# Vector-engine ordering in the per-block attention loop of a hand-synchronised two-layer GNN kernel

A Trainium2 kernel in raw Bass, reviewed for correctness before it was run.

## The reference

~~~python
import numpy as np
import jax
import jax.numpy as jnp
def _softmax(x, axis=-1):
    return jax.nn.softmax(x, axis=axis)
def _gelu(x):
    return jax.nn.gelu(x, approximate=True)
def _silu(x):
    return jax.nn.silu(x)
def _sigmoid(x):
    return jax.nn.sigmoid(x)
def _layernorm(x, axis=-1, eps=1e-05):
    m = jnp.mean(x, axis=axis, keepdims=True)
    v = jnp.var(x, axis=axis, keepdims=True)
    return (x - m) / jnp.sqrt(v + eps)
def _scatter_add(tgt, idx, src, axis=0):
    return tgt.at[idx].add(src)
def _segment_sum(src, seg, n):
    return jax.ops.segment_sum(src, seg, n)
kernel_name = 'mk_gnn_preln_d2_gnn_r8_421809'
def setup_inputs(seed: int=0):
    np.random.seed(seed)
    _w = jnp.asarray
    def _rec_inputs():
        import jax
        import jax.numpy as jnp
        _gk = jax.random.key(seed)
        x = -0.0002117 + 1 * jax.random.normal(jax.random.fold_in(_gk, 1), (6250, 256), jnp.float32)
        src = jax.random.randint(jax.random.fold_in(_gk, 2), (200000,), 0, 6250, jnp.int32)
        dst = jax.random.randint(jax.random.fold_in(_gk, 3), (200000,), 0, 6250, jnp.int32)
        _o = jnp.argsort(dst, stable=True)
        src = src[_o]
        dst = dst[_o]
        return (x, src, dst)
    x, src, dst = _rec_inputs()
    def _L0_gnn_setup():
        import jax, jax.numpy as jnp
        import numpy as np
        N_NODES = 12500
        N_EDGES = 400000
        IN_F = 256
        OUT_F = 256
        NEG_SLOPE = 0.2
        key = jax.random.key(seed)
        ks = jax.random.split(key, 8)
        x = jax.random.normal(ks[0], (N_NODES, IN_F), dtype=jnp.float32)
        Wv = jax.random.normal(ks[1], (IN_F, OUT_F), dtype=jnp.float32) / np.sqrt(IN_F)
        bv = jnp.zeros((OUT_F,), dtype=jnp.float32)
        wq = jax.random.normal(ks[2], (OUT_F,), dtype=jnp.float32) / np.sqrt(OUT_F)
        bq = jnp.zeros((), dtype=jnp.float32)
        wk = jax.random.normal(ks[3], (OUT_F,), dtype=jnp.float32) / np.sqrt(OUT_F)
        bk = jnp.zeros((), dtype=jnp.float32)
        src = jax.random.randint(ks[4], (N_EDGES,), 0, N_NODES, dtype=jnp.int32)
        dst = jax.random.randint(ks[5], (N_EDGES,), 0, N_NODES, dtype=jnp.int32)
        return {'x': x, 'Wv': Wv, 'bv': bv, 'wq': wq, 'bq': bq, 'wk': wk, 'bk': bk, 'src': src, 'dst': dst}
    _L0_gnn_all = _L0_gnn_setup()
    _L0_gnn_in = {k: v for k, v in _L0_gnn_all.items() if k in ('Wv', 'bv', 'wq', 'bq', 'wk', 'bk')}
    del _L0_gnn_all
    def _L1_gnn_setup():
        import jax, jax.numpy as jnp
        import numpy as np
        N_NODES = 3125
        N_EDGES = 50000
        D = 256
        key = jax.random.key(seed)
        k1, k2, k3, k4, k5 = jax.random.split(key, 5)
        feat = jax.random.normal(k1, (N_NODES, D), dtype=jnp.float32)
        src = jax.random.randint(k2, (N_EDGES,), 0, N_NODES, dtype=jnp.int32)
        dst = jax.random.randint(k3, (N_EDGES,), 0, N_NODES, dtype=jnp.int32)
        a = float(np.sqrt(6.0 / (D + D)))
        W1 = jax.random.uniform(k4, (D, D), minval=-a, maxval=a, dtype=jnp.float32)
        W2 = jax.random.uniform(k5, (D, D), minval=-a, maxval=a, dtype=jnp.float32)
        b = jnp.zeros((D,), dtype=jnp.float32)
        return {'feat': feat, 'W1': W1, 'W2': W2, 'b': b, 'src': src, 'dst': dst}
    _L1_gnn_all = _L1_gnn_setup()
    _L1_gnn_in = {k: v for k, v in _L1_gnn_all.items() if k in ('W1', 'W2', 'b')}
    del _L1_gnn_all
    return {'x': x, 'src': src, 'dst': dst, 'L0_gnn_Wv': _L0_gnn_in['Wv'], 'L0_gnn_bv': _L0_gnn_in['bv'], 'L0_gnn_wq': _L0_gnn_in['wq'], 'L0_gnn_bq': _L0_gnn_in['bq'], 'L0_gnn_wk': _L0_gnn_in['wk'], 'L0_gnn_bk': _L0_gnn_in['bk'], 'L1_gnn_W1': _L1_gnn_in['W1'], 'L1_gnn_W2': _L1_gnn_in['W2'], 'L1_gnn_b': _L1_gnn_in['b']}
def reference(x, src, dst, L0_gnn_Wv, L0_gnn_bv, L0_gnn_wq, L0_gnn_bq, L0_gnn_wk, L0_gnn_bk, L1_gnn_W1, L1_gnn_W2, L1_gnn_b):
    import jax
    import jax.numpy as jnp
    def _L0_gnn_ref(x, Wv, bv, wq, bq, wk, bk, src, dst):
        import jax, jax.numpy as jnp
        import numpy as np
        N_NODES = 12500
        N_EDGES = 400000
        IN_F = 256
        OUT_F = 256
        NEG_SLOPE = 0.2
        n = x.shape[0]
        h = x @ Wv + bv
        q = h @ wq + bq
        k = h @ wk + bk
        e = q[src] + k[dst]
        c = jnp.where(e > 0, e, NEG_SLOPE * e)
        m = jax.ops.segment_max(c, dst, num_segments=n)
        ex = jnp.exp(c - m[dst])
        s = jax.ops.segment_sum(ex, dst, num_segments=n)
        attn = ex / s[dst]
        msg = h[src] * attn[:, None]
        out = jax.ops.segment_sum(msg, dst, num_segments=n)
        return out
    def _L1_gnn_ref(feat, W1, W2, b, src, dst):
        import jax, jax.numpy as jnp
        import numpy as np
        N_NODES = 3125
        N_EDGES = 50000
        D = 256
        n = feat.shape[0]
        ones = jnp.ones(src.shape[0], dtype=feat.dtype)
        out_deg = jnp.maximum(jax.ops.segment_sum(ones, src, num_segments=n), 1.0)
        in_cnt = jax.ops.segment_sum(ones, dst, num_segments=n)
        t1 = feat @ W1
        msg = t1[src] + feat[src] * feat[dst] @ W2
        scale = jnp.sqrt(out_deg[src]) * jnp.sqrt(out_deg[dst])
        msg = msg / scale[:, None]
        agg = jax.ops.segment_sum(msg, dst, num_segments=n)
        embed = jnp.where(in_cnt[:, None] > 0, t1 + agg, jnp.zeros_like(t1))
        embed = embed + b
        embed = jax.nn.leaky_relu(embed, negative_slope=0.01)
        norm = jnp.linalg.norm(embed, axis=1, keepdims=True)
        embed = embed / jnp.maximum(norm, 1e-12)
        return embed
    h = jnp.maximum(_layernorm(x, axis=-1), 0.0)
    x = x + _L0_gnn_ref(h, L0_gnn_Wv, L0_gnn_bv, L0_gnn_wq, L0_gnn_bq, L0_gnn_wk, L0_gnn_bk, src, dst)
    h = jnp.maximum(_layernorm(x, axis=-1), 0.0)
    x = x + _L1_gnn_ref(h, L1_gnn_W1, L1_gnn_W2, L1_gnn_b, src, dst)
    return x
_drawn_inputs = setup_inputs
def setup_inputs(seed=0):
    import zlib
    import numpy as np
    out = dict(_drawn_inputs(seed))
    spreads = {'L0_gnn_bv': (0.0, 0.1), 'L1_gnn_b': (0.0, 2.0)}
    factors = {'L0_gnn_wk': 2.81, 'L1_gnn_W2': 2.819}
    for name, (base, spread) in spreads.items():
        noise = np.random.default_rng([zlib.crc32(name.encode()), seed]).standard_normal(out[name].shape)
        drawn = base * np.exp(spread * noise) if base else spread * noise
        out[name] = jnp.asarray(drawn.astype(out[name].dtype))
    for name, factor in factors.items():
        out[name] = (out[name] * factor).astype(out[name].dtype)
    return out
~~~

## The kernel before

This version failed with a data race:

~~~text
RaceCondition: Single-core race (core 0)
WRITE(mcol) without proper synchronization with prior op READ(mcol) which is DVE instruction #495, but this WRITE is only synchronized with DVE instructions through #493.
Prior Instruction I-1154 : DVE TensorTensor out=[dt.float32@sm_set+6:[[12, 125], [1, 1]]] in=[dt.float32@mcol_set:R[DVE_tmp_1148][[50, 125], [1, 1]], dt.float32@sm_set+5:[[12, 125], [1, 1]]] op=AluOpType.subtract  update:S[corr_in]++1
Current Instruction I-1155 : DVE TensorCopy out=[dt.float32@mcol_set:R[DVE_tmp_1148][[50, 125], [1, 1]]] in=[dt.float32@sm_set+5:[[12, 125], [1, 1]]]  update:S[dve_c]++1
~~~

~~~python
import concourse.bass as bass
from concourse import mybir
from contextlib import ExitStack
N, D, E = 6250, 256, 200000
P = 125
NB = N // P
T = 34
TC = T // 2
WIN = T * 128
RMAX = -(-E // WIN)
TW = 264
ONE, QC, RS = D, D + 1, D
EC = E // P
SPL = 160
NS = E // SPL
HT = EC // NB
BIG = 1e28
NODST = 7000.0
MAGIC = 12582912.0
def gnn(nc, x, src, dst, Wv, bv, wq, bq, wk, bk, W1, W2, b1, out):
    f32, bf16, i32, u32, u8 = mybir.dt.float32, mybir.dt.bfloat16, mybir.dt.int32, mybir.dt.uint32, mybir.dt.uint8
    ALU, ACT, AX = mybir.AluOpType, mybir.ActivationFunctionType, mybir.AxisListType
    edges = nc.dram_tensor("edges", (E + WIN, 2), i32).ap()
    splits = nc.dram_tensor("splits", (NS,), f32).ap()
    startd = nc.dram_tensor("startd", (NB + 1,), f32).ap()
    wind = nc.dram_tensor("wind", (1, RMAX * NB), i32).ap()
    tab0 = nc.dram_tensor("tab0", (N, TW), f32).ap()
    tab1 = nc.dram_tensor("tab1", (N, TW), f32).ap()
    x1d = nc.dram_tensor("x1d", (N, D), f32).ap()
    ctx = ExitStack()
    with ctx:
        def sb(name, shape, dt=f32):
            return ctx.enter_context(nc.sbuf_tensor(name, shape, dt))
        def pb(name, shape, dt=f32):
            return ctx.enter_context(nc.psum_tensor(name, shape, dt))
        def sem(name):
            return ctx.enter_context(nc.semaphore(name))
        rows = [sb(f"rows{h}", [128, T, TW]) for h in range(2)]
        wts = [sb(f"wts{h}", [128, T, P]) for h in range(2)]
        acc = sb("acc", [P, NB, D + 1])
        edge = [sb(f"edge{h}", [128, T, 2], i32) for h in range(2)]
        ndl = [sb(f"ndl{h}", [128, T]) for h in range(2)]
        oh_lo_m = sb("oh_lo_m", [P, HT * P], bf16)
        oh_lo = oh_lo_m[:].rearrange("p (t s) -> p t s", s=P)
        oh_hi = sb("oh_hi", [P, HT, NB], bf16)
        src_lo = sb("src_lo", [P, EC], u8)
        src_hi = sb("src_hi", [P, EC], u8)
        slot_i = sb("slot_i", [128, 128], i32)
        slot = sb("slot", [128, 128])
        slot_b = sb("slot_b", [128, 128], bf16)
        part_i = sb("part_i", [128, 1], i32)
        part = sb("part", [128, 1])
        ident = sb("ident", [128, 128])
        ones = sb("ones", [128, 128])
        base_i = sb("base_i", [128, NB], i32)
        base = sb("base", [128, NB])
        thr = sb("thr", [128, 1])
        first = sb("first", [128, RMAX + 1])
        later = sb("later", [128, RMAX + 1])
        rstep_i = sb("rstep_i", [1, RMAX + 1], i32)
        rstep = sb("rstep", [1, RMAX + 1])
        Wv_s = sb("Wv_s", [128, 2, D])
        W1_s = sb("W1_s", [128, 2, D])
        W2_s = sb("W2_s", [128, 2, D])
        bv_s, wq_s, wk_s, b1_s = (sb(n, [P, D]) for n in ("bv_s", "wq_s", "wk_s", "b1_s"))
        bqk = sb("bqk", [P, 2])
        mv = sb("mv", [P, NB, 2])
        rstd = sb("rstd", [P, NB])
        nmr = sb("nmr", [P, NB])
        rstd1 = sb("rstd1", [P, NB])
        nmr1 = sb("nmr1", [P, NB])
        kcol = sb("kcol", [P, NB])
        mcol = sb("mcol", [P, NB])
        outdeg = sb("outdeg", [P, NB])
        sod = sb("sod", [P, NB])
        rso = sb("rso", [P, NB])
        filled = sb("filled", [P, NB])
        stats = sb("stats", [P, NB, 6])
        hn = [sb(f"hn{h}", [P, D]) for h in range(2)]
        hT = [sb(f"hT{h}", [128, 4, P]) for h in range(2)]
        trow = [sb(f"trow{h}", [P, TW]) for h in range(2)]
        junk = sb("junk", [P, D])
        xt = [sb(f"xt{h}", [P, D]) for h in range(2)]
        x1t = [sb(f"x1t{h}", [P, D]) for h in range(2)]
        U, F = x1t, hn
        y = [sb(f"y{h}", [P, D]) for h in range(2)]
        qm = sb("qm", [128, 3, P])
        dk = sb("dk", [P, P])
        dm = sb("dm", [P, P])
        sm = sb("sm", [P, 12])
        spl_s = sb("spl_s", [P, EC // SPL])
        cnt = sb("cnt", [NB + 1, 6])
        chunk = sb("chunk", [NB + 1, SPL], i32)
        chunk_f = sb("chunk_f", [NB + 1, SPL])
        chunk_i = sb("chunk_i", [NB + 1, 1], u32)
        st_row = sb("st_row", [1, NB + 1])
        gap = sb("gap", [1, NB])
        rnd_f = sb("rnd_f", [1, RMAX + 4])
        rnd = sb("rnd", [1, 1], i32)
        padi = sb("padi", [128, T, 2], i32)
        win = wts[1][0:1, :, :].rearrange("p a b -> p (a b)")[:, 0:RMAX * NB].bitcast(i32)
        spl_b = oh_lo_m[0:NB + 1, 0:2 * NS].bitcast(f32)
        srcs = wts[0][0:P, :, :].rearrange("p a b -> p (a b)")[:, 0:EC].bitcast(i32)
        dsts = wts[0][0:P, :, :].rearrange("p a b -> p (a b)")[:, EC:2 * EC].bitcast(i32)
        pairs = wts[1][0:P, :, :].rearrange("p a b -> p (a b)")[:, 0:2 * EC].bitcast(i32) \
            .rearrange("p (e c) -> p e c", c=2)
        tmp_hi = rows[0][0:P, :, :].rearrange("p a b -> p (a b)")[:, T * TW - EC:T * TW]
        tmp_lo = rows[1][0:P, :, :].rearrange("p a b -> p (a b)")[:, T * TW - EC:T * TW]
        XH = NB // 2
        xs = [rows[h][0:P, :, :].rearrange("p a b -> p (a b)")[:, 0:XH * D]
              .rearrange("p (t d) -> p t d", d=D) for h in range(2)]
        ps_q = pb("ps_q", [128, 512])
        ps_b = pb("ps_b", [128, 2, 256])
        ps_h = pb("ps_h", [128, 512])
        ps_a = [pb(f"ps_a{h}", [128, 512]) for h in range(2)]
        ps_t = pb("ps_t", [128, 4, 128])
        ps_o = pb("ps_o", [128, 512])
        names = """edges_in consts_in x_in0 x_in1 xhalf iotas dve_iota pairs_made pairs_out pads_made split_made
            split_out split_in chunk_at chunk_in start_made start_out start_in windows_made windows_out lohi
            pre_std pre_rstd pre_scaled hn_made hn_T hT_made h_ps h_row pre_tab
            edge_in0 edge_in1 ndl_made0 ndl_made1 sq_made0 sq_made1 got00 got01 got10 got11
            used00 used01 used10 used11 half_max qT_made dk_made dm_made kb_made mb_made
            e_made0 e_made1 w_made0 w_made1 corr_in corr_made acc_made0 acc_made1
            oh_made hist_ps hist_made x_in_l0 x_in_l1 x1_made0 x1_made1 std1_in std1_made
            scaled1 f_made0 f_made1 f_out0 f_out1 x1_out0 x1_out1 deg_made sod_made rs_made rs_out
            eq_made x1_in0 x1_in1 f2_made0 f2_made1 up_made upT_made upT_copied o_ps o_read ss_made norm_made
            y_out0 y_out1 y_made0 y_made1 settled dve_c pool_c""".split()
        S = {n: sem(n) for n in names}
        def flat(t):
            return t.rearrange("p a b -> p (a b)")
        def over_tiles(col, n, w):
            return col.unsqueeze(1).to_broadcast([col.shape[0], n, w])
        def over_slots(col, n, w):
            return col.unsqueeze(2).to_broadcast([col.shape[0], n, w])
        def settle(eng):
            eng.sem_inc(S["settled"], 1)
        def rounds(eng):
            return eng.value_load(rnd[0:1, 0:1], min_val=1, max_val=RMAX)
        block = ctx.enter_context(nc.Block())
        @block.sync
        def _(sp):
            sp.dma_start(dsts, dst.rearrange("(p e) -> p e", p=P)).then_inc(S["edges_in"], 16)
            sp.dma_start(srcs, src.rearrange("(p e) -> p e", p=P)).then_inc(S["edges_in"], 16)
            xv = x.rearrange("(t p) d -> p t d", p=P)
            for h in range(2):
                sp.dma_start(xs[h], xv[:, h * XH:(h + 1) * XH, :]).then_inc(S[f"x_in{h}"], 16)
            sp.wait_ge(S["split_made"], 1)
            sp.dma_start(splits.rearrange("(p s) -> p s", p=P), spl_s[:]).then_inc(S["split_out"], 16)
            sp.wait_ge(S["split_out"], 16)
            sp.dma_start(spl_b, splits.unsqueeze(0).to_broadcast([NB + 1, NS])).then_inc(S["split_in"], 16)
            sp.wait_ge(S["pairs_made"], 1)
            sp.dma_start(edges[0:E, :].rearrange("(p e) c -> p e c", p=P), pairs).then_inc(S["pairs_out"], 16)
            sp.wait_ge(S["pads_made"], 1)
            sp.dma_start(edges[E:E + WIN, :].rearrange("(p e) c -> p e c", p=128), padi[:]).then_inc(S["pairs_out"], 16)
            sp.wait_ge(S["start_made"], 1)
            sp.dma_start(startd.unsqueeze(1), cnt[:, 4:5]).then_inc(S["start_out"], 16)
            sp.wait_ge(S["start_out"], 16)
            sp.dma_start(st_row[:], startd.unsqueeze(0)).then_inc(S["start_in"], 16)
            sp.wait_ge(S["pairs_out"], 32)
            sp.wait_ge(S["windows_made"], 1)
            sp.dma_start(wind, win).then_inc(S["windows_out"], 16)
            with sp.Fori(0, XH) as p:
                for h in range(2):
                    sp.wait_ge(S["h_row"], 2 * p + h + 1)
                    sp.dma_start(tab0[bass.ds((2 * p + h) * P, P), :], trow[h][:]).then_inc(S["pre_tab"], 16)
            sp.wait_ge(S["windows_out"], 16)
            R = rounds(sp)
            sp.wait_ge(S["pre_tab"], 16 * NB)
            with sp.Fori(0, R) as r:
                with sp.Fori(0, XH) as p:
                    k = r * XH + p
                    for h in range(2):
                        e0 = sp.value_load(wind[0:1, bass.ds(r * NB + 2 * p + h, 1)], min_val=0, max_val=E)
                        sp.wait_ge(S[f"got{h}1"], k * TC * 16)
                        sp.wait_ge(S[f"ndl_made{h}"], k)
                        sp.dma_start(edge[h][:], edges[bass.ds(e0, WIN), :].rearrange("(p e) c -> p e c", p=128)) \
                            .then_inc(S[f"edge_in{h}"], 16)
                        sp.wait_ge(S[f"x1_made{h}"], k)
                        sp.dma_start(xt[h][:], x[bass.ds((2 * p + h) * P, P), :]).then_inc(S[f"x_in_l{h}"], 16)
            KR = R * XH
            for h in range(2):
                sp.wait_ge(S[f"x1_out{h}"], KR * 16)
            sp.wait_ge(S["f_out0"], KR * 16)
            sp.wait_ge(S["f_out1"], KR * 16)
            sp.wait_ge(S["rs_made"], 1)
            with nc.allow_non_contiguous_dma(reason="one column of the table"):
                sp.dma_start(tab1.rearrange("(t p) c -> p t c", p=P)[:, :, RS:RS + 1], rso[:].unsqueeze(2)) \
                    .then_inc(S["rs_out"], 16)
            with sp.Fori(0, R) as r:
                with sp.Fori(0, XH) as p:
                    k = r * XH + p + KR
                    for h in range(2):
                        e0 = sp.value_load(wind[0:1, bass.ds(r * NB + 2 * p + h, 1)], min_val=0, max_val=E)
                        sp.wait_ge(S[f"got{h}1"], k * TC * 16)
                        sp.wait_ge(S[f"ndl_made{h}"], k)
                        sp.dma_start(edge[h][:], edges[bass.ds(e0, WIN), :].rearrange("(p e) c -> p e c", p=128)) \
                            .then_inc(S[f"edge_in{h}"], 16)
                        sp.wait_ge(S[f"y_made{h}"], r * XH + p)
                        sp.dma_start(xt[h][:], x1d[bass.ds((2 * p + h) * P, P), :]).then_inc(S[f"x1_in{h}"], 16)
            for h in range(2):
                sp.wait_ge(S[f"y_out{h}"], KR * 16)
            settle(sp)
        @block.gpsimd
        def _(pool):
            nc.gpsimd.iota(slot_i[:], [[1, 128]], base=0, channel_multiplier=0).then_inc(S["iotas"], 1)
            nc.gpsimd.iota(part_i[:], [[0, 1]], base=0, channel_multiplier=1).then_inc(S["iotas"], 1)
            nc.gpsimd.iota(base_i[:], [[P, NB]], base=0, channel_multiplier=0).then_inc(S["iotas"], 1)
            nc.gpsimd.iota(rstep_i[:], [[WIN, RMAX + 1]], base=0, channel_multiplier=0).then_inc(S["iotas"], 1)
            nc.gpsimd.memset(ones[:], 1.0).then_inc(S["iotas"], 1)
            nc.gpsimd.memset(later[:, 0:1], 0.0).then_inc(S["iotas"], 1)
            nc.gpsimd.memset(later[:, 1:RMAX + 1], 1.0).then_inc(S["iotas"], 1)
            nc.gpsimd.memset(first[:, 0:1], 1.0).then_inc(S["iotas"], 1)
            nc.gpsimd.memset(first[:, 1:RMAX + 1], 0.0).then_inc(S["iotas"], 1)
            nc.gpsimd.memset(outdeg[:], 0.0).then_inc(S["iotas"], 1)
            nc.gpsimd.memset(mcol[:], -1e30).then_inc(S["iotas"], 1)
            for h in range(2):
                nc.gpsimd.memset(trow[h][:, D:TW], 0.0).then_inc(S["pool_c"], 1)
                pool.wait_ge(S["pool_c"], h + 1)
                nc.gpsimd.memset(trow[h][:, ONE:ONE + 1], 1.0).then_inc(S["iotas"], 1)
            nc.gpsimd.memset(padi[:, :, 0:1], 0).then_inc(S["pool_c"], 1)
            nc.gpsimd.memset(padi[:, :, 1:2].bitcast(f32), NODST).then_inc(S["pool_c"], 1)
            pool.wait_ge(S["pool_c"], 4)
            pool.sem_inc(S["pads_made"], 1)
            nc.gpsimd.memset(acc[:], 0.0).then_inc(S["iotas"], 1)
            pool.wait_ge(S["edges_in"], 32)
            nc.gpsimd.tensor_scalar(tmp_hi, srcs, 0.5, 1.0 / P, ALU.add, ALU.mult).then_inc(S["pool_c"], 1)
            pool.wait_ge(S["pool_c"], 5)
            nc.gpsimd.tensor_scalar(tmp_hi, tmp_hi, -0.5, None, ALU.add).then_inc(S["pool_c"], 1)
            pool.wait_ge(S["pool_c"], 6)
            nc.gpsimd.tensor_scalar(tmp_hi, tmp_hi, MAGIC, None, ALU.add).then_inc(S["pool_c"], 1)
            pool.wait_ge(S["pool_c"], 7)
            nc.gpsimd.tensor_scalar(tmp_hi, tmp_hi, -MAGIC, None, ALU.add).then_inc(S["pool_c"], 1)
            pool.wait_ge(S["pool_c"], 8)
            nc.gpsimd.tensor_copy(src_hi[:], tmp_hi).then_inc(S["lohi"], 1)
            nc.gpsimd.tensor_scalar(tmp_lo, tmp_hi, -float(P), None, ALU.mult).then_inc(S["lohi"], 1)
            pool.wait_ge(S["chunk_at"], 1)
            nc.gpsimd.indirect_dma_start(chunk[:], None, dst.rearrange("(a b) -> a b", b=1),
                                         bass.IndirectOffsetOnAxis(chunk_i[:], 0)).then_inc(S["chunk_in"], 16)
            pool.wait_ge(S["lohi"], 3)
            pool.wait_ge(S["pre_tab"], 16 * NB)
            pool.wait_ge(S["windows_made"], 1)
            R = rounds(pool)
            for layer in range(2):
                table = (tab0, tab1)[layer]
                if layer:
                    pool.wait_ge(S["rs_out"], 16)
                with pool.Fori(0, R) as r:
                    with pool.Fori(0, XH) as p:
                        k = r * XH + p + (R * XH if layer else 0)
                        for h in range(2):
                            pool.wait_ge(S[f"edge_in{h}"], 16 * (k + 1))
                            for c in range(2):
                                pool.wait_ge(S[f"used{h}{c}"], k)
                                settle(pool)
                                for t in range(c * TC, (c + 1) * TC):
                                    nc.gpsimd.indirect_dma_start(
                                        rows[h][:, t, :], None, table,
                                        bass.IndirectOffsetOnAxis(edge[h][:, t, 0:1].bitcast(u32), 0)) \
                                        .then_inc(S[f"got{h}{c}"], 16)
        @block.vector
        def _(dve):
            V = nc.vector
            made = [0, 0]
            def own(ins):
                made[0] += 1
                ins.then_inc(S["dve_c"], 1)
                dve.wait_ge(S["dve_c"], made[1] + made[0])
            dve.wait_ge(S["edges_in"], 32)
            own(V.tensor_copy(pairs[:, :, 1:2].bitcast(f32), dsts.unsqueeze(2)))
            V.tensor_copy(spl_s[:], pairs[:, 0:EC:SPL, 1:2].bitcast(f32).rearrange("p e c -> p (e c)")).then_inc(S["split_made"], 1)
            V.tensor_copy(pairs[:, :, 0:1], srcs.unsqueeze(2)).then_inc(S["pairs_made"], 1)
            dve.wait_ge(S["iotas"], 14)
            own(V.tensor_copy(slot[:], slot_i[:]))
            own(V.tensor_copy(slot_b[:], slot_i[:]))
            own(V.tensor_copy(part[:], part_i[:]))
            own(V.tensor_copy(base[:], base_i[:]))
            own(V.tensor_copy(rstep[:], rstep_i[:]))
            V.tensor_scalar(ident[:], slot[:], part[:, 0:1], None, ALU.is_equal).then_inc(S["dve_iota"], 1)
            own(V.tensor_scalar(thr[:], part[:], float(P), None, ALU.mult))
            dve.wait_ge(S["split_in"], 16)
            own(V.tensor_scalar(spl_b, spl_b, thr[0:NB + 1, 0:1], None, ALU.is_lt))
            own(V.tensor_reduce(cnt[:, 0:1], spl_b, AX.X, ALU.add))
            own(V.tensor_scalar(cnt[:, 1:2], cnt[:, 0:1], -1.0, 0.0, ALU.add, ALU.max))
            own(V.tensor_scalar(cnt[:, 2:3], cnt[:, 1:2], float(SPL), None, ALU.mult))
            V.tensor_copy(chunk_i[:], cnt[:, 2:3]).then_inc(S["chunk_at"], 1)
            for h in range(2):
                dve.wait_ge(S[f"x_in{h}"], 16)
                for t in range(XH):
                    last = V.bn_stats(stats[:, h * XH + t, :], xs[h][:, t, :])
                own(last)
            for t in range(NB):
                last = V.bn_aggr(mv[:, t, :], stats[:, t, :])
            own(last)
            own(V.tensor_scalar(nmr[:].unsqueeze(2), mv[:, :, 1:2], 1e-5, None, ALU.add))
            V.tensor_scalar(nmr[:], nmr[:], 1.0, None, ALU.mult).then_inc(S["pre_std"], 1)
            dve.wait_ge(S["pre_rstd"], 1)
            own(V.reciprocal(rstd[:], rstd[:]))
            own(V.tensor_tensor(nmr[:].unsqueeze(2), mv[:, :, 0:1], rstd[:].unsqueeze(2), ALU.mult))
            V.tensor_scalar(nmr[:], nmr[:], -1.0, None, ALU.mult).then_inc(S["pre_scaled"], 1)
            dve.wait_ge(S["chunk_in"], 16)
            own(V.tensor_copy(chunk_f[:], chunk[:]))
            own(V.tensor_scalar(chunk_f[:], chunk_f[:], thr[0:NB + 1, 0:1], None, ALU.is_lt))
            own(V.tensor_reduce(cnt[:, 3:4], chunk_f[:], AX.X, ALU.add))
            V.tensor_tensor(cnt[:, 4:5], cnt[:, 3:4], cnt[:, 2:3], ALU.add).then_inc(S["start_made"], 1)
            dve.wait_ge(S["lohi"], 2)
            V.tensor_tensor(src_lo[:], tmp_lo, srcs, ALU.add).then_inc(S["lohi"], 1)
            dve.wait_ge(S["start_in"], 16)
            dve.wait_ge(S["pairs_out"], 32)
            own(V.tensor_tensor(win.rearrange("p (r b) -> p r b", b=NB), over_tiles(st_row[:, 0:NB], RMAX, NB),
                                over_slots(rstep[:, 0:RMAX], RMAX, NB), ALU.add))
            own(V.tensor_scalar(win, win, float(E), None, ALU.min))
            own(V.tensor_tensor(gap[:], st_row[:, 1:NB + 1], st_row[:, 0:NB], ALU.subtract))
            own(V.tensor_reduce(rnd_f[:, 0:1], gap[:], AX.X, ALU.max))
            own(V.tensor_scalar(rnd_f[:, 2:2 + RMAX], rstep[:, 0:RMAX], rnd_f[:, 0:1], None, ALU.is_lt))
            own(V.tensor_reduce(rnd_f[:, 1:2], rnd_f[:, 2:2 + RMAX], AX.X, ALU.add))
            V.tensor_scalar(rnd[:], rnd_f[:, 1:2], 1.0, None, ALU.max).then_inc(S["windows_made"], 1)
            dve.wait_ge(S["consts_in"], 9 * 16)
            made[1], start = made[0], made[0]
            made[0] = 0
            n_own = 3
            with dve.Fori(0, XH) as p:
                for h in range(2):
                    made[0] = 0
                    made[1] = start + (2 * p + h) * n_own
                    t = 2 * p + h
                    dve.wait_ge(S["h_ps"], t + 1)
                    if h == 0:
                        dve.wait_ge(S["pre_tab"], 32 * p)
                    own(V.tensor_tensor(trow[h][:, 0:D], ps_a[h][0:P, 0:D], bv_s[:], ALU.add))
                    own(V.tensor_tensor_reduce(out=junk[:], in0=trow[h][:, 0:D], in1=wq_s[:], scale=1.0, scalar=0.0,
                                               op0=ALU.mult, op1=ALU.add, accum_out=sm[:, 0:1]))
                    own(V.tensor_tensor_reduce(out=junk[:], in0=trow[h][:, 0:D], in1=wk_s[:], scale=1.0, scalar=0.0,
                                               op0=ALU.mult, op1=ALU.add, accum_out=sm[:, 1:2]))
                    V.tensor_scalar(kcol[:, bass.ds(t, 1)], sm[:, 1:2], bqk[:, 1:2], None, ALU.add)
                    V.tensor_scalar(trow[h][:, QC:QC + 1], sm[:, 0:1], bqk[:, 0:1], None, ALU.add).then_inc(S["h_row"], 1)
                    assert made[0] == n_own
            dve.wait_ge(S["lohi"], 3)
            R = rounds(dve)
            start += NB * n_own
            n_own = 19
            with dve.Fori(0, R) as r:
                with dve.Fori(0, XH) as p:
                    k = r * XH + p
                    for h in range(2):
                        i, b = 2 * k + h, 2 * p + h
                        col = bass.ds(b, 1)
                        made[0], made[1] = 0, start + i * n_own
                        w = wts[h]
                        dve.wait_ge(S[f"edge_in{h}"], 16 * (k + 1))
                        V.tensor_scalar(ndl[h][:].unsqueeze(2), edge[h][:, :, 1:2].bitcast(f32), -1.0, base[:, col],
                                        ALU.mult, ALU.add).then_inc(S[f"ndl_made{h}"], 1)
                        V.tensor_scalar(dk[:], ident[0:P, 0:P], kcol[:, col], None, ALU.mult).then_inc(S["dk_made"], 1)
                        for c in range(2):
                            part_ = w[:, c * TC:(c + 1) * TC, :]
                            if c == 0:
                                dve.wait_ge(S[f"sq_made{h}"], k + 1)
                            dve.wait_ge(S[f"got{h}{c}"], TC * 16 * (k + 1))
                            own(V.scalar_tensor_tensor(
                                out=part_, in0=part_, scalar=-BIG,
                                in1=rows[h][:, c * TC:(c + 1) * TC, QC:QC + 1].to_broadcast([128, TC, P]),
                                op0=ALU.mult, op1=ALU.add))
                            own(V.tensor_reduce(qm[:, c, :], part_.rearrange("p t s -> p s t"), AX.X, ALU.max))
                        V.tensor_tensor(qm[:, 2, :], qm[:, 0, :], qm[:, 1, :], ALU.max).then_inc(S["half_max"], 1)
                        dve.wait_ge(S["qT_made"], i + 1)
                        own(V.tensor_reduce(sm[:, 2:3], ps_q[0:P, 0:128], AX.X, ALU.max))
                        own(V.tensor_tensor(sm[:, 3:4], sm[:, 2:3], kcol[:, col], ALU.add))
                        own(V.scalar_tensor_tensor(out=sm[:, 4:5], in0=sm[:, 3:4], scalar=0.2, in1=sm[:, 3:4],
                                                   op0=ALU.mult, op1=ALU.max))
                        own(V.tensor_tensor(sm[:, 5:6], sm[:, 4:5], mcol[:, col], ALU.max))
                        V.tensor_scalar(dm[:], ident[0:P, 0:P], sm[:, 5:6], None, ALU.mult).then_inc(S["dm_made"], 1)
                        V.tensor_tensor(sm[:, 6:7], mcol[:, col], sm[:, 5:6], ALU.subtract).then_inc(S["corr_in"], 1)
                        own(V.tensor_copy(mcol[:, col], sm[:, 5:6]))
                        dve.wait_ge(S["kb_made"], i + 1)
                        for c in range(2):
                            part_ = w[:, c * TC:(c + 1) * TC, :]
                            own(V.tensor_tensor(part_, part_, over_tiles(ps_b[:, 0, 0:P], TC, P), ALU.add))
                            own(V.scalar_tensor_tensor(out=part_, in0=part_, scalar=0.2, in1=part_,
                                                       op0=ALU.mult, op1=ALU.max))
                            if c == 0:
                                dve.wait_ge(S["mb_made"], i + 1)
                            V.tensor_tensor(part_, part_, over_tiles(ps_b[:, 1, 0:P], TC, P),
                                            ALU.subtract).then_inc(S[f"e_made{c}"], 1)
                        dve.wait_ge(S["hist_ps"], i)
                        cols = bass.ds(b * HT, HT)
                        V.tensor_tensor(oh_lo, over_tiles(slot_b[0:P, 0:P], HT, P),
                                        over_slots(src_lo[:, cols], HT, P), ALU.is_equal).then_inc(S["oh_made"], 1)
                        V.tensor_tensor(oh_hi[:], over_tiles(slot_b[0:P, 0:NB], HT, NB),
                                        over_slots(src_hi[:, cols], HT, NB), ALU.is_equal).then_inc(S["oh_made"], 1)
                        dve.wait_ge(S["corr_made"], i + 1)
                        dve.wait_ge(S[f"used{h}1"], k + 1)
                        own(V.scalar_tensor_tensor(out=acc[:, col, :].rearrange("p a d -> p (a d)"),
                                                   in0=acc[:, col, :].rearrange("p a d -> p (a d)"),
                                                   scalar=sm[:, 7:8], in1=ps_a[h][0:P, 0:D + 1],
                                                   op0=ALU.mult, op1=ALU.add))
                        own(V.tensor_scalar(sm[:, 8:9], acc[:, col, D:D + 1].rearrange("p a d -> p (a d)"), 1e-30, None, ALU.max))
                        own(V.reciprocal(sm[:, 8:9], sm[:, 8:9]))
                        dve.wait_ge(S[f"x_in_l{h}"], 16 * (k + 1))
                        dve.wait_ge(S[f"x1_out{h}"], 16 * k)
                        dve.wait_ge(S[f"f_made{h}"], k)
                        made[0] += 1
                        V.scalar_tensor_tensor(out=x1t[h][:], in0=acc[:, col, 0:D].rearrange("p a d -> p (a d)"),
                                               scalar=sm[:, 8:9], in1=xt[h][:],
                                               op0=ALU.mult, op1=ALU.add).then_inc(S["dve_c"], 1)
                        dve.wait_ge(S["dve_c"], made[1] + made[0])
                        dve.sem_inc(S[f"x1_made{h}"], 1)
                        made[0] += 1
                        V.bn_stats(stats[:, 0, :], x1t[h][:]).then_inc(S["dve_c"], 1)
                        dve.wait_ge(S["dve_c"], made[1] + made[0])
                        settle(dve)
                        own(V.bn_aggr(mv[:, 0, :], stats[:, 0, :]))
                        V.tensor_scalar(sm[:, 9:10], mv[:, 0, 1:2], 1e-5, None, ALU.add).then_inc(S["std1_in"], 1)
                        dve.wait_ge(S["std1_made"], i + 1)
                        V.reciprocal(rstd1[:, col], sm[:, 10:11]).then_inc(S["scaled1"], 1)
                        dve.wait_ge(S["scaled1"], 2 * i + 1)
                        V.scalar_tensor_tensor(out=nmr1[:, col], in0=mv[:, 0, 0:1], scalar=-1.0, in1=rstd1[:, col],
                                               op0=ALU.mult, op1=ALU.mult).then_inc(S["scaled1"], 1)
                        dve.wait_ge(S["hist_ps"], i + 1)
                        V.scalar_tensor_tensor(out=outdeg[:], in0=ps_h[0:P, 0:NB], scalar=first[0:P, bass.ds(r, 1)],
                                               in1=outdeg[:], op0=ALU.mult, op1=ALU.add).then_inc(S["hist_made"], 1)
                        assert made[0] == n_own, made[0]
            steps0 = R * NB
            dve.wait_ge(S["hist_made"], steps0)
            start0 = start + steps0 * n_own
            made[0], made[1] = 0, start0
            V.tensor_scalar(outdeg[:], outdeg[:], 1.0, None, ALU.max).then_inc(S["deg_made"], 1)
            own(V.tensor_scalar(filled[:].unsqueeze(2), acc[:, :, D:D + 1], 0.0, None, ALU.is_gt))
            dve.wait_ge(S["sod_made"], 1)
            V.reciprocal(rso[:], sod[:]).then_inc(S["rs_made"], 1)
            dve.wait_ge(S["rs_made"], 1)
            n_pre = made[0]
            n_own = 8
            with dve.Fori(0, R) as r:
                with dve.Fori(0, XH) as p:
                    j = r * XH + p
                    k = j + R * XH
                    for h in range(2):
                        i, b = 2 * j + h, 2 * p + h
                        col = bass.ds(b, 1)
                        made[0], made[1] = 0, start0 + n_pre + i * n_own
                        w = wts[h]
                        dve.wait_ge(S[f"edge_in{h}"], 16 * (k + 1))
                        made[0] += 1
                        V.tensor_scalar(ndl[h][:].unsqueeze(2), edge[h][:, :, 1:2].bitcast(f32), base[:, col], None,
                                        ALU.subtract).then_inc(S["dve_c"], 1)
                        dve.wait_ge(S["dve_c"], made[1] + made[0])
                        dve.sem_inc(S[f"ndl_made{h}"], 1)
                        dve.wait_ge(S[f"used{h}1"], k)
                        own(V.tensor_tensor(w[:], over_tiles(slot[:, 0:P], T, P), over_slots(ndl[h][:], T, P), ALU.is_equal))
                        for c in range(2):
                            part_ = w[:, c * TC:(c + 1) * TC, :]
                            dve.wait_ge(S[f"got{h}{c}"], TC * 16 * (k + 1))
                            V.tensor_tensor(part_, part_,
                                            rows[h][:, c * TC:(c + 1) * TC, RS:RS + 1].to_broadcast([128, TC, P]),
                                            ALU.mult).then_inc(S[f"w_made{c}"], 1)
                        dve.wait_ge(S[f"used{h}1"], k + 1)
                        av = acc[:, col, 0:D].rearrange("p a d -> p (a d)")
                        own(V.scalar_tensor_tensor(out=av, in0=av, scalar=later[0:P, bass.ds(r, 1)],
                                                   in1=ps_a[h][0:P, 0:D], op0=ALU.mult, op1=ALU.add))
                        dve.wait_ge(S[f"f2_made{h}"], j + 1)
                        V.scalar_tensor_tensor(out=U[h][:], in0=av, scalar=rso[:, col], in1=F[h][:],
                                               op0=ALU.mult, op1=ALU.add).then_inc(S["up_made"], 1)
                        V.scalar_tensor_tensor(out=F[h][:], in0=av, scalar=rso[:, col], in1=F[h][:],
                                               op0=ALU.mult, op1=ALU.mult).then_inc(S["up_made"], 1)
                        dve.wait_ge(S["o_ps"], i + 1)
                        dve.wait_ge(S[f"y_out{h}"], 16 * j)
                        own(V.scalar_tensor_tensor(out=y[h][:], in0=ps_o[0:P, 0:D], scalar=filled[:, col], in1=b1_s[:],
                                                   op0=ALU.mult, op1=ALU.add))
                        dve.sem_inc(S["o_read"], 1)
                        own(V.scalar_tensor_tensor(out=y[h][:], in0=y[h][:], scalar=0.01, in1=y[h][:],
                                                   op0=ALU.mult, op1=ALU.max))
                        V.tensor_tensor_reduce(out=junk[:], in0=y[h][:], in1=y[h][:], scale=1.0, scalar=0.0,
                                               op0=ALU.mult, op1=ALU.add, accum_out=sm[:, 0:1]).then_inc(S["ss_made"], 1)
                        dve.wait_ge(S["norm_made"], i + 1)
                        own(V.tensor_scalar(sm[:, 1:2], sm[:, 2:3], 1e-12, None, ALU.max))
                        own(V.reciprocal(sm[:, 3:4], sm[:, 1:2]))
                        dve.wait_ge(S[f"x1_in{h}"], 16 * (j + 1))
                        own(V.scalar_tensor_tensor(out=y[h][:], in0=y[h][:], scalar=sm[:, 3:4], in1=xt[h][:],
                                                   op0=ALU.mult, op1=ALU.add))
                        dve.sem_inc(S[f"y_made{h}"], 1)
                        assert made[0] == n_own, made[0]
        @block.scalar
        def _(act):
            A = nc.scalar
            for w_s, w_d in ((Wv_s, Wv), (W1_s, W1), (W2_s, W2)):
                act.dma_start(w_s[:], w_d.rearrange("(c p) n -> p c n", p=128)).then_inc(S["consts_in"], 16)
            for r_s, r_d in ((bv_s, bv), (wq_s, wq), (wk_s, wk), (b1_s, b1)):
                act.dma_start(r_s[:], r_d.unsqueeze(0).to_broadcast([P, D])).then_inc(S["consts_in"], 16)
            for c, s_d in enumerate((bq, bk)):
                act.dma_start(bqk[:, c:c + 1], s_d.unsqueeze(0).to_broadcast([P, 1])).then_inc(S["consts_in"], 16)
            act.wait_ge(S["pre_std"], 1)
            A.activation(rstd[:], nmr[:], ACT.Sqrt).then_inc(S["pre_rstd"], 1)
            act.wait_ge(S["pre_scaled"], 1)
            for t in range(NB):
                h = t % 2
                if t >= 2:
                    act.wait_ge(S["hn_T"], t - 1)
                A.activation(hn[h][:], xs[t // XH][:, t % XH, :], ACT.Relu, bias=nmr[:, t:t + 1],
                             scale=rstd[:, t:t + 1]).then_inc(S["hn_made"], 1)
                act.wait_ge(S["hn_T"], t + 1)
                A.activation(hT[h][:, 0:2, :], ps_t[:, 2 * h:2 * h + 2, 0:P], ACT.Copy).then_inc(S["hT_made"], 1)
            act.wait_ge(S["windows_out"], 16)
            R = rounds(act)
            with act.Fori(0, R) as r:
                with act.Fori(0, XH) as p:
                    k = r * XH + p
                    for h in range(2):
                        i, b = 2 * k + h, 2 * p + h
                        col = bass.ds(b, 1)
                        act.wait_ge(S[f"ndl_made{h}"], k + 1)
                        act.wait_ge(S[f"used{h}1"], k)
                        for t in range(T):
                            last = A.activation(wts[h][:, t, :], slot[:, 0:P], ACT.Square, bias=ndl[h][:, t:t + 1])
                        last.then_inc(S[f"sq_made{h}"], 1)
                        act.wait_ge(S["corr_in"], i + 1)
                        A.activation(sm[:, 7:8], sm[:, 6:7], ACT.Exp).then_inc(S["corr_made"], 1)
                        for c in range(2):
                            act.wait_ge(S[f"e_made{c}"], i + 1)
                            part_ = wts[h][:, c * TC:(c + 1) * TC, :]
                            A.activation(part_, part_, ACT.Exp).then_inc(S[f"w_made{c}"], 1)
                        act.wait_ge(S["std1_in"], i + 1)
                        A.activation(sm[:, 10:11], sm[:, 9:10], ACT.Sqrt).then_inc(S["std1_made"], 1)
                        act.wait_ge(S["scaled1"], 2 * i + 2)
                        act.wait_ge(S[f"f_out{h}"], 16 * k)
                        A.activation(trow[h][:, 0:D], x1t[h][:], ACT.Relu, bias=nmr1[:, col],
                                     scale=rstd1[:, col]).then_inc(S[f"f_made{h}"], 1)
                        rows_of = bass.ds(b * P, P)
                        act.dma_start(x1d[rows_of, :], x1t[h][:]).then_inc(S[f"x1_out{h}"], 16)
                        act.wait_ge(S[f"f_made{h}"], k + 1)
                        act.dma_start(tab1[rows_of, :], trow[h][:]).then_inc(S[f"f_out{h}"], 16)
            act.wait_ge(S["deg_made"], 1)
            A.activation(sod[:], outdeg[:], ACT.Sqrt).then_inc(S["sod_made"], 1)
            with act.Fori(0, R) as r:
                with act.Fori(0, XH) as p:
                    j = r * XH + p
                    for h in range(2):
                        i, b = 2 * j + h, 2 * p + h
                        col = bass.ds(b, 1)
                        act.wait_ge(S[f"x1_in{h}"], 16 * (j + 1))
                        act.wait_ge(S["upT_made"], i)
                        A.activation(F[h][:], xt[h][:], ACT.Relu, bias=nmr1[:, col],
                                     scale=rstd1[:, col]).then_inc(S[f"f2_made{h}"], 1)
                        act.wait_ge(S["upT_made"], i + 1)
                        A.activation(hT[h][:], ps_t[:, :, 0:P], ACT.Copy).then_inc(S["upT_copied"], 1)
                        act.wait_ge(S["ss_made"], i + 1)
                        A.activation(sm[:, 2:3], sm[:, 0:1], ACT.Sqrt).then_inc(S["norm_made"], 1)
                        act.wait_ge(S[f"y_made{h}"], j + 1)
                        act.dma_start(out[bass.ds(b * P, P), :], y[h][:]).then_inc(S[f"y_out{h}"], 16)
        @block.tensor
        def _(pe):
            TE = nc.tensor
            pe.wait_ge(S["dve_iota"], 1)
            pe.wait_ge(S["consts_in"], 9 * 16)
            with pe.Fori(0, XH) as p:
                for h in range(2):
                    t = 2 * p + h
                    pe.wait_ge(S["hn_made"], t + 1)
                    if h == 0:
                        pe.wait_ge(S["hT_made"], 2 * p)
                    for c in range(2):
                        last = TE.transpose(ps_t[:, 2 * h + c, 0:P], hn[h][:, c * 128:(c + 1) * 128], ident[0:P, 0:P])
                    last.then_inc(S["hn_T"], 1)
                    pe.wait_ge(S["hT_made"], t + 1)
                    if h == 0:
                        pe.wait_ge(S["h_row"], 2 * p)
                    for c in range(2):
                        last = TE.matmul(ps_a[h][0:P, 0:D], hT[h][:, c, :], Wv_s[:, c, :], start=(c == 0), stop=(c == 1))
                    last.then_inc(S["h_ps"], 1)
            pe.wait_ge(S["windows_made"], 1)
            pe.wait_ge(S["h_row"], NB)
            R = rounds(pe)
            def sums(h, k, i, width):
                for c in range(2):
                    pe.wait_ge(S[f"w_made{c}"], i + 1)
                    for t in range(c * TC, (c + 1) * TC):
                        last = TE.matmul(ps_a[h][0:P, 0:width], wts[h][:, t, :], rows[h][:, t, 0:width],
                                         start=(t == 0), stop=(t == T - 1))
                    last.then_inc(S[f"used{h}{c}"], 1)
            with pe.Fori(0, R) as r:
                with pe.Fori(0, XH) as p:
                    k = r * XH + p
                    for h in range(2):
                        i = 2 * k + h
                        pe.wait_ge(S["dk_made"], i + 1)
                        pe.wait_ge(S["e_made1"], i)
                        TE.matmul(ps_b[:, 0, 0:P], ones[0:P, :], dk[:], start=True, stop=True).then_inc(S["kb_made"], 1)
                        pe.wait_ge(S["half_max"], i + 1)
                        TE.transpose(ps_q[0:P, 0:128], qm[:, 2, :], ident[:]).then_inc(S["qT_made"], 1)
                        pe.wait_ge(S["dm_made"], i + 1)
                        TE.matmul(ps_b[:, 1, 0:P], ones[0:P, :], dm[:], start=True, stop=True).then_inc(S["mb_made"], 1)
                        sums(h, k, i, D + 1)
                        pe.wait_ge(S["oh_made"], 2 * i + 2)
                        pe.wait_ge(S["hist_made"], i)
                        for t in range(HT):
                            last = TE.matmul(ps_h[0:P, 0:NB], oh_lo[:, t, :], oh_hi[:, t, :], start=(t == 0), stop=(t == HT - 1))
                        last.then_inc(S["hist_ps"], 1)
            with pe.Fori(0, R) as r:
                with pe.Fori(0, XH) as p:
                    j = r * XH + p
                    k = j + R * XH
                    for h in range(2):
                        i = 2 * j + h
                        sums(h, k, 2 * k + h, D)
                        pe.wait_ge(S["up_made"], 2 * i + 2)
                        pe.wait_ge(S["upT_copied"], i)
                        for c in range(4):
                            m = (U, F)[c // 2][h]
                            last = TE.transpose(ps_t[:, c, 0:P], m[:, c % 2 * 128:(c % 2 + 1) * 128], ident[0:P, 0:P])
                        last.then_inc(S["upT_made"], 1)
                        pe.wait_ge(S["upT_copied"], i + 1)
                        pe.wait_ge(S["o_read"], i)
                        for c in range(4):
                            last = TE.matmul(ps_o[0:P, 0:D], hT[h][:, c, :], (W1_s, W2_s)[c // 2][:, c % 2, :],
                                             start=(c == 0), stop=(c == 3))
                        last.then_inc(S["o_ps"], 1)
_INS = ["x", "src", "dst", "L0_gnn_Wv", "L0_gnn_bv", "L0_gnn_wq", "L0_gnn_bq", "L0_gnn_wk", "L0_gnn_bk",
        "L1_gnn_W1", "L1_gnn_W2", "L1_gnn_b"]
def kernel(**inputs):
    import numpy as _np
    import concourse.bacc as _bacc
    from concourse import mybir as _mybir
    from concourse.bass_utils import run_bass_kernel_spmd as _run
    nc = _bacc.Bacc("TRN2", target_bir_lowering=False, num_devices=1)
    arrays, args = {}, []
    for name in _INS:
        a = _np.ascontiguousarray(inputs[name])
        if a.ndim == 0:
            a = a.reshape(1)
        arrays[f"in_{name}"] = a
        args.append(nc.dram_tensor(f"in_{name}", a.shape, _mybir.dt.from_np(a.dtype), kind="ExternalInput").ap())
    args.append(nc.dram_tensor("out_0", (N, D), _mybir.dt.float32, kind="ExternalOutput").ap())
    gnn(nc, *args)
    r = _run(nc, [arrays], core_ids=[0])
    return r.results[0]["out_0"]
~~~

## The change

The kernel runs a pre-norm attention GNN layer and a degree-normalised GNN layer over 50 blocks of 125 nodes. For each edge window it gathers node rows by indirect DMA and reduces them with one-hot matmuls under hand-written semaphores. The change makes the Vector engine wait for its own subtraction, which forms the softmax correction from the old running maximum, before it copies the new maximum into `mcol`. The correction and the stored maximum then stay in order on every step of the layer-0 loop.

~~~diff
--- before.py
+++ after.py
@@ -368,8 +368,9 @@
                                                    op0=ALU.mult, op1=ALU.max))
                         own(V.tensor_tensor(sm[:, 5:6], sm[:, 4:5], mcol[:, col], ALU.max))
                         V.tensor_scalar(dm[:], ident[0:P, 0:P], sm[:, 5:6], None, ALU.mult).then_inc(S["dm_made"], 1)
                         V.tensor_tensor(sm[:, 6:7], mcol[:, col], sm[:, 5:6], ALU.subtract).then_inc(S["corr_in"], 1)
+                        dve.wait_ge(S["corr_in"], i + 1)
                         own(V.tensor_copy(mcol[:, col], sm[:, 5:6]))
                         dve.wait_ge(S["kb_made"], i + 1)
                         for c in range(2):
                             part_ = w[:, c * TC:(c + 1) * TC, :]
~~~

## The check

The check is the build for the chip, then a run in the instruction-level simulator with its race detector on. The run must end, and the outputs must be finite and agree with the reference within bounds. The ways it can end:

A. it passes
B. a data race: two accesses to the same memory (SBUF, PSUM or DRAM) that nothing orders, a PSUM bank conflict among them
C. a semaphore race: a wait that different increments can meet, or an increment or clear that is not ordered with a wait and can change what the wait sees
D. deadlock or hang: instructions wait on each other for ever, whether the build finds the cycle, the simulator stops, or the run times out
E. NaN or inf turns up in an output or on the way
F. wrong values: finite, but they differ from the reference by more than the check allows
G. a read of memory that was never written or still holds another tile's data, or an access out of bounds
H. the build refuses the kernel: no space, an operand or instruction that the hardware rules do not allow, or a check of the builder such as low-precision accumulation
I. the chip stops the program with an error

## The review, before the run

**The changed wait.** `corr_in` rises once per step, on the subtract that reads `mcol[:, col]`. The new `dve.wait_ge(S["corr_in"], i + 1)` with i = 2k + h is met by exactly that increment. It cannot hang, because the subtract is already issued. It adds no `own`, so `n_own = 19` still holds: 4 + 4 + 1 + 4 + 3 + 3. The reported hazard is closed.

**What the old report teaches.** In this report the detector treats a write after an unsynchronised read on the same engine as a race, even between adjacent Vector instructions. DVE #495 falls in step i = 0, counting each `tensor_tensor_reduce` twice. Everything after it has therefore never been checked.

**Rest of layer 0, found safe.**
- `wts[h]`: Square waits for `used{h}1 >= k`. The Vector ops on it before the subtract are `own`ed, and Exp waits for `e_made{c}`.
- `rows[h]`: gathers wait for `used{h}{c} >= k`. The Vector read of `QC` precedes those matmuls through `e_made` and `w_made`.
- `ndl[h]`: the earlier `sq_made{h}` wait covers the Square readers.
- `x1t[h]`: guarded by `x1_out{h} >= 16*k` and `f_made{h} >= k`. `xt[h]` is guarded by `x1_made{h}`.
- `sm` columns 6, 7, 9 and 10 are handed over through `corr_in`/`corr_made` and `std1_in`/`std1_made`.
- `oh_lo`/`oh_hi` are guarded by `hist_ps >= i`, and `ps_h` by `hist_made >= i`.
- `edge[h]` is reloaded after `got{h}1` and `ndl_made{h}`, not after `got{h}0`, so the c = 0 gathers lean on queue order. At k = 1 that load is released before #495, and the earlier run did not object.
- Edges per block average 4000 with a deviation near 63, against a window of 4352, so R should be 1.

**Doubtful: `ps_b`.** Its shape [128, 2, 256] in fp32 is one 2 KiB bank. The Vector add reads `ps_b[:, 0, 0:P]` after `kb_made` only. PE may be writing `ps_b[:, 1, 0:P]` at that time, released by `dm_made`. The `mb_made` wait comes only after the first add and leaky step. The Trainium skill's PSUM page says that two engines in one bank and quadrant collide even at disjoint columns. If the detector works by bank, this is reported at i = 0.

**Least trusted: `F[h]` in layer 1.** Two adjacent Vector instructions stand with nothing between them:
- `V.scalar_tensor_tensor(out=U[h][:], ..., in1=F[h][:], ...)` reads `F[h]`.
- `V.scalar_tensor_tensor(out=F[h][:], ..., in1=F[h][:], ...)` overwrites `F[h]`.

Both only do `.then_inc(S["up_made"], 1)`, and the Vector engine never waits on `up_made`. The last synchronised Vector instruction is the `own`ed `av` update just before them. The `f2_made` wait covers only ACT's write of `F[h]`. This is the same pattern as the old `mcol` failure: a read, then an unsynchronised write of the same bytes. Lockstep streaming might well give the right numbers, but the detector already rejected that shape. It occurs at j = 0, h = 0, so it cannot be missed if the run reaches it.

**Rest of layer 1.** `n_own = 8` is right. `w_made{c}` continues from layer 0 with index 2k + h. `tab1` is complete before the gathers, through `f_out`, `rs_made` and `rs_out`. `ps_t` is guarded by `upT_copied` and `ps_o` by `o_read`. The Vector writes of `y[h]` are `own`ed, and `y_out{h}` guards its reuse.

**Deadlock.** PE, ACT, DVE, SP and Pool were followed through two steps. Each wait has its producer earlier in some stream, and no cycle appears.

**Numerics.** `-BIG` times a squared distance up to 4.9e7 gives about 4.9e35, inside fp32. The first correction is exp(-1e30) = 0. The factoring `(av*rso + F) @ W1 + (av*rso*F) @ W2` matches the reference.

**Build.** The previous version already built, and one more wait does not change that.

A 3%, B 92%, C 1%, D 1%, E 0.5%, F 1%, G 0.5%, H 0.5%, I 0.5%

Forecast: B

## The result

The version failed with a data race.

~~~text
PsumBankConflict: PSUM bank conflict (core 0): DVE READ(ps_b) and the earlier PE WRITE(ps_b) both use PSUM bank 1, partitions 0-31, and nothing orders them: the earlier instruction is PE instruction #203 and engine DVE is only synchronized with PE instructions through #202. Two engines may not access one 2048-byte PSUM bank within the same 32-partition quadrant at the same time, reads included and whether or not their bytes overlap (here partitions 0-127 on PE and 0-127 on DVE): the bank is one single-ported RAM per partition and the hardware does not arbitrate. On trn2 the NEFF runs to completion and NRT reports TRAINIUM_NC_ERROR_TYPE_PSUM_COLLISION (NRT_EXEC_COMPLETED_WITH_ERR, code 1004), a colliding read can return corrupted data and a colliding Activation or DVE write is mostly dropped; measured for every pairing of a PE write, an Activation read or write and a DVE read or write in one block, clean across quadrants and across banks. Order the two with a semaphore wait, or put them on different banks. (neuron-cc's scheduler fences such pairs, in a pass concourse does not run; Tile serializes the accesses to each PSUM bank.)
Prior Instruction I-2138 :  PE Matmult wait:S[dm_made]>=R[PE_tmp_2130] out=[dt.float32@ps_b_set+256:[[512, 128], [1, 125]]] in=[dt.float32@dm_set:[[125, 125], [1, 125]], dt.float32@ones_set:[[128, 125], [1, 128]]] start_tensor_calc=True stop_tensor_calc=True tile_size=(128, 128) tile_position=(0, 0)  update:S[mb_made]++1
Current Instruction I-1161 : DVE TensorTensor wait:S[kb_made]>=R[DVE_tmp_1132] out=[dt.float32@wts0_set:[[4250, 128], [1, 2125]]] in=[dt.float32@wts0_set:[[4250, 128], [1, 2125]], dt.float32@ps_b_set:[[512, 128], [0, 17], [1, 125]]] op=AluOpType.add  update:S[dve_c]++1
~~~

## The repair

A later version passed the same check. Against the failing version:

~~~diff
--- before.py
+++ after.py
@@ -110,11 +110,13 @@
         xs = [rows[h][0:P, :, :].rearrange("p a b -> p (a b)")[:, 0:XH * D]
               .rearrange("p (t d) -> p t d", d=D) for h in range(2)]
         ps_q = pb("ps_q", [128, 512])
-        ps_b = pb("ps_b", [128, 2, 256])
+        ps_k = pb("ps_k", [128, 512])
+        ps_m = pb("ps_m", [128, 512])
         ps_h = pb("ps_h", [128, 512])
         ps_a = [pb(f"ps_a{h}", [128, 512]) for h in range(2)]
         ps_t = pb("ps_t", [128, 4, 128])
         ps_o = pb("ps_o", [128, 512])
+        ps_tt = [ps_t[:], ps_o[:].rearrange("p (c n) -> p c n", n=128)]
         names = """edges_in consts_in x_in0 x_in1 xhalf iotas dve_iota pairs_made pairs_out pads_made split_made
             split_out split_in chunk_at chunk_in start_made start_out start_in windows_made windows_out lohi
             pre_std pre_rstd pre_scaled hn_made hn_T hT_made h_ps h_row pre_tab
@@ -370,16 +372,16 @@
                         V.tensor_scalar(dm[:], ident[0:P, 0:P], sm[:, 5:6], None, ALU.mult).then_inc(S["dm_made"], 1)
                         V.tensor_tensor(sm[:, 6:7], mcol[:, col], sm[:, 5:6], ALU.subtract).then_inc(S["corr_in"], 1)
                         dve.wait_ge(S["corr_in"], i + 1)
-                        own(V.tensor_copy(mcol[:, col], sm[:, 5:6]))
+                        own(V.tensor_tensor(mcol[:, col], sm[:, 5:6], sm[:, 5:6], ALU.max))
                         dve.wait_ge(S["kb_made"], i + 1)
                         for c in range(2):
                             part_ = w[:, c * TC:(c + 1) * TC, :]
-                            own(V.tensor_tensor(part_, part_, over_tiles(ps_b[:, 0, 0:P], TC, P), ALU.add))
+                            own(V.tensor_tensor(part_, part_, over_tiles(ps_k[:, 0:P], TC, P), ALU.add))
                             own(V.scalar_tensor_tensor(out=part_, in0=part_, scalar=0.2, in1=part_,
                                                        op0=ALU.mult, op1=ALU.max))
                             if c == 0:
                                 dve.wait_ge(S["mb_made"], i + 1)
-                            V.tensor_tensor(part_, part_, over_tiles(ps_b[:, 1, 0:P], TC, P),
+                            V.tensor_tensor(part_, part_, over_tiles(ps_m[:, 0:P], TC, P),
                                             ALU.subtract).then_inc(S[f"e_made{c}"], 1)
                         dve.wait_ge(S["hist_ps"], i)
                         cols = bass.ds(b * HT, HT)
@@ -498,7 +500,7 @@
                 A.activation(hn[h][:], xs[t // XH][:, t % XH, :], ACT.Relu, bias=nmr[:, t:t + 1],
                              scale=rstd[:, t:t + 1]).then_inc(S["hn_made"], 1)
                 act.wait_ge(S["hn_T"], t + 1)
-                A.activation(hT[h][:, 0:2, :], ps_t[:, 2 * h:2 * h + 2, 0:P], ACT.Copy).then_inc(S["hT_made"], 1)
+                A.activation(hT[h][:, 0:2, :], ps_tt[h][:, 0:2, 0:P], ACT.Copy).then_inc(S["hT_made"], 1)
             act.wait_ge(S["windows_out"], 16)
             R = rounds(act)
             with act.Fori(0, R) as r:
@@ -558,7 +560,7 @@
                     if h == 0:
                         pe.wait_ge(S["hT_made"], 2 * p)
                     for c in range(2):
-                        last = TE.transpose(ps_t[:, 2 * h + c, 0:P], hn[h][:, c * 128:(c + 1) * 128], ident[0:P, 0:P])
+                        last = TE.transpose(ps_tt[h][:, c, 0:P], hn[h][:, c * 128:(c + 1) * 128], ident[0:P, 0:P])
                     last.then_inc(S["hn_T"], 1)
                     pe.wait_ge(S["hT_made"], t + 1)
                     if h == 0:
@@ -583,11 +585,11 @@
                         i = 2 * k + h
                         pe.wait_ge(S["dk_made"], i + 1)
                         pe.wait_ge(S["e_made1"], i)
-                        TE.matmul(ps_b[:, 0, 0:P], ones[0:P, :], dk[:], start=True, stop=True).then_inc(S["kb_made"], 1)
+                        TE.matmul(ps_k[:, 0:P], ones[0:P, :], dk[:], start=True, stop=True).then_inc(S["kb_made"], 1)
                         pe.wait_ge(S["half_max"], i + 1)
                         TE.transpose(ps_q[0:P, 0:128], qm[:, 2, :], ident[:]).then_inc(S["qT_made"], 1)
                         pe.wait_ge(S["dm_made"], i + 1)
-                        TE.matmul(ps_b[:, 1, 0:P], ones[0:P, :], dm[:], start=True, stop=True).then_inc(S["mb_made"], 1)
+                        TE.matmul(ps_m[:, 0:P], ones[0:P, :], dm[:], start=True, stop=True).then_inc(S["mb_made"], 1)
                         sums(h, k, i, D + 1)
                         pe.wait_ge(S["oh_made"], 2 * i + 2)
                         pe.wait_ge(S["hist_made"], i)
~~~

## Which parts matter

Each of these was run through the same check:

- only the part of the repair at lines 118 to 373 (from `names = """edges_in consts_in x_in0 x_in1 xhalf iotas dve_iota pairs_m`) of the failing version: failed with a data race, as before
- the repair without its part at lines 561 to 561 (from `last = TE.transpose(ps_t[:, 2 * h + c, 0:P], hn[h][:, c * 128:(c + 1) `) of the failing version: read memory that it had not written, or went out of bounds ("RuntimeError: Attempt to read data for psum tensor ps_o (id: 8) accessed memory that's uninitialized")

## Why

The fault is one PSUM bank shared by two matrices, with the second matrix's wait placed one read too late.

`ps_b = pb("ps_b", [128, 2, 256])` in fp32 is 2 × 256 × 4 = 2048 bytes per partition, exactly one bank. Half 0 takes the broadcast of `kcol`, half 1 the broadcast of the new maximum. The message shows both: the matmul writes `ps_b_set+256` and the add reads `ps_b_set` from its start.

The order of events in one step is as follows.
- PE writes half 0 (`kb_made`), transposes `qm` (`qT_made`), then waits for `dm_made`.
- The Vector engine waits for `qT_made`, computes the maximum, writes `dm` and raises `dm_made`. This releases PE's matmul into half 1, which raises `mb_made`.
- The Vector engine goes on to the subtract, the new `corr_in` wait and the `mcol` copy. It then waits for `kb_made`, which cannot order the half-1 matmul because PE issues half 0 earlier.
- It reads `over_tiles(ps_b[:, 0, 0:P], TC, P)` in the first add. `dve.wait_ge(S["mb_made"], i + 1)` comes only after that add and the leaky step.

The numbers fit the first step. PE runs 50 × (2 transposes + 2 matmuls) = 200 instructions in the pre-pass. Numbered from one, #201 is the half-0 matmul, #202 the `qm` transpose and #203 the half-1 matmul. The report says that the Vector engine is synchronised through #202 and that #203 is loose. The add writes `wts0` at offset zero with 17 × 125 = 2125 elements, so it is h = 0, c = 0. The c = 1 add follows the `mb_made` wait and is ordered.

The added `corr_in` wait did its own job: the `mcol` copy now passes at this step, and the run stops a little later in the same step.

The repair replaces `ps_b` by `ps_k` and `ps_m`, each [128, 512] fp32 and so a full bank. The first add reads `ps_k` while PE writes `ps_m`. This is a cure: the two accesses may still overlap in time, but they use different banks. The PSUM tensors go from seven banks to eight, the whole of the space. Moving the `mb_made` wait above the first add should also order the pair, since PE's matmul needs only `dm_made`, which is already raised by then. That form was not run.

The other lines do not bear on this fault.
- The rewrite of the `mcol` copy as a `max` of a value with itself stores the same value. The run with the part at lines 118 to 373, which contains this rewrite and no line that uses `ps_b`, still failed with a data race.
- `ps_tt` moves the odd pre-pass transposes to `ps_o`. In the failing version PE waits for `hT_made >= t + 1` before the matmul, and so before the next transpose into `ps_t`. All 50 pre-pass blocks ran without a report.
- The repair without line 561 shows only that writer and reader must move together: ACT read `ps_o` for h = 1 while PE still wrote `ps_t`. It does not show that this split was needed.

No run isolates the `ps_k`/`ps_m` split alone, so it is not shown whether that split by itself passes the whole check.

## On a chip

It can do harm on a chip: the Trainium skill's PSUM page says that a TensorE write and a VectorE read in one bank and quadrant at the same time raise `PSUM_COLLISION` even at disjoint columns, that the run ends with status 1004, and that the colliding read mostly returns wrong data. Whether the two overlap in time here, after the short Vector instructions between `dm_made` and the add, was not measured.

## The review in hindsight

The letter was right, and the paragraph on `ps_b` gave the true cause: one bank, the read after `kb_made` only, PE released by `dm_made`, and, if the detector works by bank, "this is reported at i = 0". The deciding step was to compare the bank's size with the tensor's shape and to ask which wait covers the half-1 write.

The ranking was wrong. The review gave the least trust to `F[h]` in layer 1 and wrote that "the detector already rejected that shape" and "it cannot be missed if the run reaches it". The later version that passed keeps both `F[h]` lines unchanged, with no wait between them, so that claim is refuted for this check. It carried over the verdict on one pair, a `TensorTensor` followed by a `TensorCopy` on `mcol`, to a pair of `scalar_tensor_tensor` instructions. Why the detector treats the two differently is not shown.

The review's own dates also favoured `ps_b`: i = 0 of layer 0 comes long before j = 0 of layer 1. `ps_b` rested on a documented bank rule, and `F[h]` on an analogy.

## What to carry to other kernels

When two PSUM results share a tensor, work out the bytes per partition and treat the bank and quadrant, not the slice, as the unit to order. For each access, ask whether another engine may be reading or writing any slice of that bank at the same time, and which wait orders the two; a wait on the slice's own producer need not cover a write to another slice. When a change clears one race report, follow the same step onward, since the next report may lie a few instructions later.
